# A change to a kernel

A Trainium2 kernel in raw Bass. Each change is traced through the code before it is run; then its result is given, and at the end why.

## The inputs

The reference program's inputs, by name, type and shape:

~~~text
x: float32 [100000, 64]
src: int32 [25000]
dst: int32 [25000]
edge_attr_64: float32 [25000, 64]
L0_gnn_gate_w: float32 [128, 1]
L0_gnn_gate_b: float32 [1]
L1_gnn_W1: float32 [64, 128]
L1_gnn_as1: float32 [2, 64]
L1_gnn_ad1: float32 [2, 64]
L1_gnn_b1: float32 [128]
L1_gnn_W2: float32 [128, 128]
L1_gnn_as2: float32 [2, 64]
L1_gnn_ad2: float32 [2, 64]
L1_gnn_b2: float32 [64]
L2_gnn_beta: float32 [1]
L3_gnn_Wl: float32 [64, 64]
L3_gnn_bl: float32 [64]
L3_gnn_Wn: float32 [64, 64]
L3_gnn_bn: float32 [64]
~~~

## The kernel

This version passes the check below. Parts that the changes do not touch are left out, as marked.

~~~python
from contextlib import ExitStack
import concourse.bass as bass
from concourse import mybir
F32 = mybir.dt.float32
I32 = mybir.dt.int32
BF16 = mybir.dt.bfloat16
ALU = mybir.AluOpType
ACT = mybir.ActivationFunctionType
# ... lines 9 to 14 stand in the diff
NC = 8
SPLIT = 112
ROWS_DONE = 2 * 16
U = 2
EPS = 1e-5
LINKS_OF_ALSO = 2
START = (20, 40)
GROUPS = (0, 10, 18, 22, 24, 25)
W1ROW, W2ROW = D + 5, 2 * D + 4
NW = W2ROW + 4 + D
SORT = 32768
FAR = 1 << 20
# ... lines 27 to 29 left out
        self.eng, self.sem, self.base, self.n = eng, sem, 0, 0
# ... lines 31 to 35 left out
    before = chain.n if chain else 0
# ... lines 37 to 46 left out
        chain.base, chain.n = 0, total + (chunks // 2 - 1) * per
# ... lines 48 to 60 left out
    before = chain.n if chain else 0
# ... lines 62 to 79 left out
def build(nc, x, src, dst, edge_attr, gate_w, gate_b, W1, as1, ad1, b1, W2, as2, ad2, b2, beta, Wl, bl, Wn, bn, out):
    ctx = ExitStack()
    with ctx:
        def sb(name, shape, dt=F32):
            return ctx.enter_context(nc.sbuf_tensor(name, shape, dt))
        def sem(name):
            return ctx.enter_context(nc.semaphore(name))
        def sems(names):
            return [sem(n) for n in names.split()]
# ... lines 89 to 96 left out
        heads_w = sb("heads_w", [128, W2ROW])
# ... lines 98 to 103 left out
        h2_bias = sb("h2_bias", [3, 3 * W2ROW], BF16)
        ones3 = sb("ones3", [3, 128], BF16)
        bias_parts = [sb(f"bias_parts{n}", [1, 3, w], BF16) for n, w in enumerate((D, D, W2ROW))]
        piece = sb("bias_part", [1, W2ROW], BF16)
        rest = sb("bias_rest", [1, W2ROW])
        wa_pair = sb("wa_pair", [128, 8])
        att1 = sb("att1", [128, 4, D])
        att2 = sb("att2", [128, 4, D])
        att_tmp = sb("att_tmp", [128, 4, D])
# ... lines 113 to 119 stand in the diff
        b2_row = sb("b2_row", [1, D])
        b2_all = sb("b2_all", [P, D])
        bn_row = sb("bn_row", [1, D])
        bn_all = sb("bn_all", [P, D])
# ... lines 124 to 129 left out
        s_v, s_g = sems("s_v s_g")
        v = Chain(nc.vector, s_v)
        pool = Chain(nc.gpsimd, s_g)
        X1 = nc.dram_tensor("x1_rows", [ROWS, W1ROW], F32).ap()
        H2 = nc.dram_tensor("h2_rows", [ROWS, W2ROW], F32).ap()
        X2 = nc.dram_tensor("x2_rows", [ROWS, D], F32).ap()
        X3 = nc.dram_tensor("x3_rows", [ROWS, D], F32).ap()
        NORM = nc.dram_tensor("norm_rows", [NODES, 2], F32).ap()
        PLACES = nc.dram_tensor("edge_places", [2, EDGES], I32).ap()
        EP = nc.dram_tensor("edge_projections", [EDGES, D], F32).ap()
# ... lines 140 to 155 stand in the diff
            for j in cols:
                g.indirect_dma_start(out=to[:, j, :] if len(to.shape) == 3 else to[:, j:j + 1], out_offset=None, in_=table,
                                     in_offset=bass.IndirectOffsetOnAxis(ap=idx[:, j:j + 1], axis=0)).then_inc(done, 16)
        bounds = {}
# ... lines 160 to 163 left out
        def scatter(g, table, frm, idx, cols, done):
            for j in range(cols):
                g.indirect_dma_start(out=table, out_offset=bass.IndirectOffsetOnAxis(ap=idx[:, j:j + 1], axis=0),
                                     in_=frm[:, j, :] if len(frm.shape) == 3 else frm[:, j:j + 1], in_offset=None,
# ... lines 168 to 174 stand in the diff
            (att1[:, 0:2, :], as1.unsqueeze(0).to_broadcast([128, H, D])),
            (att1[:, 2:4, :], ad1.unsqueeze(0).to_broadcast([128, H, D])),
            (att2[:, 0:2, :], as2.unsqueeze(0).to_broadcast([128, H, D])),
            (att2[:, 2:4, :], ad2.unsqueeze(0).to_broadcast([128, H, D])),
# ... lines 179 to 181 left out
            (gw[:, :, :], gate_w.rearrange("(s f) o -> o s f", s=2).to_broadcast([P, 2, D])),
            (gb[:, :], gate_b.unsqueeze(0).to_broadcast([P, 1])),
            (beta_all[:, :], beta.unsqueeze(0).to_broadcast([P, 1])),
        ]
# ... lines 186 to 191 stand in the diff
                    sp.dma_start(to, frm).then_inc(s_w, 16)
                sp.wait_ge(s_made, 1)
                for h in range(2):
                    half = slice(h * D, h * D + D)
                    sp.dma_start(wl_diag[half, half], Wl).then_inc(s_wd, 16)
                    sp.dma_start(wn_diag[half, half], Wn).then_inc(s_wd, 16)
                sp.wait_ge(s_made, 2)
                sp.dma_start(node_w[D:D + 1, :], bias_row[:, :]).then_inc(s_wd, 16)
                for h in range(2):
                    half = slice(h * D, h * D + D)
                    sp.dma_start(wn_pair[half, half], out_w[:, :]).then_inc(s_wd, 16)
                for to, frm, times, width in ((wn_bias, bias_parts[0], NC, D), (wl_bias, bias_parts[1], NC, D), (h2_bias, bias_parts[2], 3, W2ROW)):
                    for k in range(3):
                        sp.dma_start(to[k:k + 1, :].rearrange("o (c f) -> o c f", f=width),
                                     frm[:, k].unsqueeze(1).to_broadcast([1, times, width])).then_inc(s_wd, 16)
                sp.wait_ge(s_wd, (4 + 1 + 2 + 9) * 16)
            @block.gpsimd
            def _(g):
                pool.link(g.memset(ident[:, :], 0.0))
                pool.link(g.affine_select(out=ident[:, :], in_=ident[:, :], compare_op=ALU.not_equal, fill=1.0,
                                          base=0, pattern=[[-1, 128]], channel_multiplier=1))
# ... lines 213 to 221 stand in the diff
                dve.wait_ge(s_w, 16 * len(loads))
                for k in range(4):
                    part = slice((k % H) * D, (k % H) * D + D)
                    v.link(dve.tensor_tensor(att_tmp[:, k, :], w1_dup[:, part], att1[:, k, :], ALU.mult))
# ... lines 226 to 235 left out
                dve.wait_ge(s_mixp, 1)
# ... lines 237 to 240 left out
                done.then_inc(s_w1sb, 1)
                dve.wait_ge(s_mixp, 2)
# ... lines 243 to 246 left out
                y_cols = slice(W2ROW + 4, NW)
                v.link(dve.tensor_copy(heads_w[:, :], bank[3][:, 0:W2ROW]))
                v.link(dve.tensor_copy(node_w[0:D, 0:W2ROW], bank[1][0:D, 0:W2ROW]))
                v.link(dve.tensor_copy(node_w[0:D, W2ROW:W2ROW + 4], wa[0:D, :]))
# ... lines 251 to 255 left out
                v.link(dve.tensor_copy(bias_row[:, 0:W2ROW], bank[2][0:1, 0:W2ROW]))
                v.link(dve.tensor_tensor(bias_row[:, y_cols], bank[2][0:1, W2ROW:W2ROW + D], b2_row[:, :], ALU.add))
# ... lines 258 to 260 left out
                for row, to, w in ((bn_row, bias_parts[0], D), (bl_row, bias_parts[1], D), (bias_row, bias_parts[2], W2ROW)):
                    v.link(dve.tensor_copy(rest[:, 0:w], row[:, 0:w]))
# ... lines 263 to 266 left out
                for u in range(U):
                    dve.memset(x1_in[u][:, :, D:D + 1], 1.0)
                    done = dve.memset(r_x1[u][:, :, D:D + 1], 1.0)
                done.then_inc(s_made, 1)
            @block.tensor
            def _(pe):
                pe.wait_ge(s_w, 16 * len(loads))
                pe.wait_ge(s_const, 1)
                pe.transpose(bank[0][:, 0:D], w1_dup[0:D, :], ident[0:D, 0:D]).then_inc(s_mixp, 1)
                pe.wait_ge(s_w1sb, 1)
                pe.matmul(bank[3][:, 0:W2ROW], w1_t_diag[:, :], w2_ext[:, :], start=True, stop=True)
                for rows, w in ((bank[1][0:D, :], w1_t[:, :]), (bank[2][0:1, :], b1_col[:, :])):
                    pe.matmul(rows[:, 0:W2ROW], w, w2_ext[:, :], start=True, stop=True)
                    done = pe.matmul(rows[:, W2ROW:W2ROW + D], w, w2_mean[:, :], start=True, stop=True)
# ... lines 281 to 289 stand in the diff
        n_var2, n_sd2, n_r2 = ([sb(f"n_{n}{u}", [P, NC]) for u in range(U)] for n in ("var2", "sd2", "r2"))
        e_dup = [sb(f"e_dup{u}", [P, NC, 2, D]) for u in range(U)]
        NCH = NJ // NC
        def phase(name, names, double=""):
# ... lines 294 to 298 left out
        def wide(t, width=D):
            return t.unsqueeze(2).to_broadcast([P, t.shape[1], width])
# ... lines 301 to 306 left out
        def h2_slot(c):
            return bank[4 + c // 3][0:P, c % 3 * W2ROW:c % 3 * W2ROW + W2ROW]
# ... lines 309 to 311 left out
        def node_rows(t, i, u, width):
            return t.rearrange("(p j) f -> p (j f)", p=P)[:, bass.ds((2 * i + u) * NC * width, NC * width)]
# ... lines 314 to 326 left out
        def nodes_sp(sp):
            def load(i, u):
                rows_dma(sp, flat(n_in[u][:, :, :]), node_rows(x, i, u, D), sn.loaded[u])
            def store(i):
                for u in range(U):
                    sp.wait_ge(sn.terms, 4 * i + 2 * u + 2)
                    rows_dma(sp, node_rows(X1[EDGES:ROWS], i, u, W1ROW), flat(r_x1[u][:, :, :]), sn.x1_out[u])
                    sp.wait_ge(sn.row, 4 * i + 2 * u + 2)
# ... lines 335 to 357 left out
        def nodes_dve(dve, gate_dots):
            def body(i, a, b, c):
                j, k = i - 1, i - 2
                if b:
                    for u in range(U):
                        dve.wait_ge(sn.squares, 2 * j + u + 1)
                        dve.tensor_reduce(n_var[u][:, :], n_sq[u][:, :, :], AX, ALU.add).then_inc(sn.var, 1)
                if c:
                    for u in range(U):
                        if not is_at(i, 2):
                            dve.wait_ge(sn.x1_out[u], ROWS_DONE * k)
                        dve.tensor_copy(r_x1[u][:, :, 0:D], x1_in[u][:, :, 0:D]).then_inc(sn.x1_rows, 1)
                if b:
                    for u in range(U):
# ... lines 372 to 376 left out
                        dve.tensor_tensor(x1_in[u][:, :, 0:D], n_c[u][:, :, :], wide(n_r[u][:, :]), ALU.mult).then_inc(sn.x1, 1)
                if a:
                    for u in range(U):
# ... lines 380 to 382 left out
                        dve.tensor_tensor(n_c[u][:, :, :], n_in[u][:, :, :], wide(n_mean[u][:, :]), ALU.add).then_inc(sn.centred, 1)
                if c:
                    for u in range(U):
                        dve.wait_ge(sn.squares2, 4 * k + 2 * u + 2)
                        dve.tensor_reduce(n_var2[u][:, :], n_out[u][:, :, :], AX, ALU.add).then_inc(sn.var2, 1)
                    for u in range(U):
# ... lines 389 to 392 left out
                        dve.wait_ge(sn.row, 4 * k + 2 * u + 2)
                        dve.tensor_tensor(r_x2[u][:, :, :], e_dup[u][:, :, 0, :], wide(n_r2[u][:, :]), ALU.mult).then_inc(sn.x2, 1)
            skewed3(nc.vector, NPAIRS, body, v, J // NC, lambda i: gate_dots(dve, i))
        def nodes_act(act):
            def body(i, a, b, c):
# ... lines 398 to 402 left out
                for u in range(U):
                    if c:
                        act.wait_ge(sn.x1_rows, 2 * k + u + 1)
                        for h in range(2):
                            act.wait_ge(sn.product, 4 * k + 2 * u + h + 1)
                            y = product[h][:, :, :, W2ROW + 4:NW]
                            nc.scalar.copy(half(r_x1[u][:, :, D + 1:W1ROW], h), product[h][:, :, :, W2ROW:W2ROW + 4]).then_inc(sn.terms, 1)
                            nc.scalar.activation(half(n_out[u][:, :, :], h), y, ACT.Square, scale=D ** -0.5).then_inc(sn.squares2, 1)
# ... lines 411 to 414 left out
                            nc.scalar.copy(half(r_h2[u][:, :, :], h), product[h][:, :, :, 0:W2ROW]).then_inc(sn.row, 1)
# ... lines 416 to 418 left out
                if a:
                    for u in range(U):
                        act.wait_ge(sn.centred, 2 * i + u + 1)
                        nc.scalar.activation(flat(n_sq[u][:, :, :]), flat(n_c[u][:, :, :]), ACT.Square, scale=D ** -0.5).then_inc(sn.squares, 1)
# ... lines 423 to 427 left out
        def nodes_pe(pe):
            def body(i, a, b, c):
                j, k = i - 1, i - 2
                for u in range(U):
                    if c:
                        pe.wait_ge(sn.turned_sb, 2 * k + u + 1)
                        for h in range(2):
                            if u or not is_at(i, 2):
                                pe.wait_ge(sn.row, 4 * k - 1 + 2 * u + h)
                            for n in range(NC // 2):
                                at = (h * NC // 2 + n) * P
# ... lines 439 to 447 left out
        def x3_sp(sp):
# ... lines 449 to 454 left out
            with nc.sync.Fori(1, X3CH // 2) as i:
                for u in range(U):
                    sp.wait_ge(sx3.x3, 2 * i - 1 + u)
                    load(i, u)
                    store(i - 1, u)
            for u in range(U):
                sp.wait_ge(sx3.x3, X3CH - 2 + u)
# ... lines 462 to 464 left out
            sp.wait_ge(sx3.x3, X3CH)
# ... lines 466 to 469 left out
        def x3_dve(dve):
            def body(i, us):
                for u in us:
                    dve.wait_ge(sx3.squares, turn(i, 1, 0, u, us))
                    dve.tensor_reduce(n_var[u][:, :], n_sq[u][:, :, :], AX, ALU.add).then_inc(sx3.var, 1)
                for u in us:
# ... lines 476 to 479 left out
                    dve.tensor_tensor(n_out[u][:, :, :], r_x2[u][:, :, :], wide(n_r[u][:, :]), ALU.mult).then_inc(sx3.x3, 1)
            pairs(nc.vector, X3CH, body, v)
        def x3_act(act):
            def body(i, us):
                for u in us:
                    act.wait_ge(sx3.loaded[u], ROWS_DONE * i + ROWS_DONE)
                    nc.scalar.activation(flat(n_sq[u][:, :, :]), flat(r_x2[u][:, :, :]), ACT.Square, scale=D ** -0.5).then_inc(sx3.squares, 1)
# ... lines 487 to 493 left out
        def out_sp(sp, part):
# ... lines 495 to 497 left out
            def store(i, u):
                sp.wait_ge(so.row, 2 * i + u + 1)
# ... lines 500 to 539 left out
        def out_act(act, part):
            start, end = part
            def body(i, a, b):
# ... lines 543 to 548 left out
                if b:
                    for u in range(U):
                        act.wait_ge(so.y, 2 * i - 1 + u)
                        nc.scalar.activation(flat(n_sq[u][:, :, :]), bank[2 + u][0:P, :], ACT.Square, scale=D ** -0.5).then_inc(so.squares, 1)
                        if not is_at(i, 1):
                            act.wait_ge(so.row, 2 * i - 3 + u)
# ... lines 555 to 559 left out
        def out_dve(dve, part):
            start, end = part
            def body(i, us):
                for u in us:
                    dve.wait_ge(so.squares, turn(i, 1, 0, u, us))
                    dve.tensor_reduce(n_var[u][:, :], n_sq[u][:, :, :], AX, ALU.add).then_inc(so.var, 1)
                for u in us:
                    dve.wait_ge(so.dev, turn(i, 1, 0, u, us))
                    v.link(dve.reciprocal(n_r[u][:, :], n_sd[u][:, :]))
                    if not is_first(i):
                        dve.wait_ge(so.stored[u], ROWS_DONE * i)
# ... lines 571 to 587 stand in the diff
        cross_in = sb("cross_in", [128, 128])
        crossed = sb("crossed", [128, P + 1])
        carry_in, ends = sb("carry_in", [P, 2]), sb("ends", [P, 2])
        carry_rows = [sb(f"carry_rows{h}", [P, D]) for h in range(2)]
        s_tin, s_tout = sems("s_tin s_tout")
        crossings = {"dve": 0, "pe": 0}
        ECH = J // NC
        def chunk(t, i, u):
            return t[:, bass.ds((2 * i + u) * NC, NC)] if len(t.shape) == 2 else t[:, bass.ds((2 * i + u) * NC, NC), :]
        def tall(row):
            return row[:, :].unsqueeze(1).to_broadcast([P, NC, D])
# ... lines 599 to 614 left out
        def transpose_pe(pe, frm, rows, cols):
            crossings["pe"] += 1
            pe.wait_ge(s_tin, crossings["pe"])
            pe.transpose(bank[0][0:cols, 0:rows], frm, ident[0:rows, 0:rows]).then_inc(s_tout, 1)
# ... lines 619 to 649 left out
        def over_segments(dve, kind, ws):
# ... lines 651 to 663 left out
            at, n = 0 if kind == "hold" else J - 1, len(ws)
# ... lines 665 to 692 left out
        s_sl, s_sio, s_sfill, s_sst, s_sorted = sems("s_sl s_sio s_sfill s_sst s_sorted")
        s_stin, s_stout = sems("s_stin s_stout")
# ... lines 695 to 721 left out
        def sort_fill_dve(dve):
            dve.memset(di_srt[:, :], 0)
            dve.memset(ki_srt[:, :], FAR).then_inc(s_sfill, 1)
# ... lines 725 to 784 left out
        s_idx, s_pre, s_deg, s_sd, s_ninit, s_places, s_placed = sems("s_idx s_pre s_deg s_sd s_ninit s_places s_placed")
        def load_order(sp, keys, done):
            sp.dma_start(key_i[:, :], edges_of(keys)).then_inc(done, 16)
            sp.dma_start(prev_i[1:P, :], keys[J - 1:EDGES - 1].rearrange("(p j) -> p j", j=J)).then_inc(done, 16)
            sp.dma_start(prev_i[0:1, 1:J], keys[0:J - 1].unsqueeze(0)).then_inc(done, 16)
            sp.dma_start(next_i[0:P - 1, :], keys[1:EDGES - J + 1].rearrange("(p j) -> p j", j=J)).then_inc(done, 16)
            sp.dma_start(next_i[P - 1:P, 0:J - 1], keys[EDGES - J + 1:EDGES].unsqueeze(0)).then_inc(done, 16)
        def order_dve(dve):
            dve.tensor_copy(key[:, :], key_i[:, :])
            dve.tensor_copy(key_prev[:, :], prev_i[:, :])
            v.link(dve.tensor_copy(key_next[:, :], next_i[:, :]))
            segments_dve(dve)
        def last_only(dve, to, tmp):
            v.link(dve.tensor_scalar(tmp, more[:, :], float(FAR), None, ALU.mult))
            v.link(dve.tensor_tensor(tmp, key[:, :], tmp, ALU.add))
            v.link(dve.tensor_copy(to, tmp))
        with nc.Block() as block:
            @block.gpsimd
# ... lines 803 to 809 stand in the diff
                load_order(sp, dst, s_idx)
                sp.wait_ge(s_pre, 2)
                sp.wait_ge(s_places, 1)
                sp.dma_start(NORM.rearrange("(p j) a -> p j a", p=P), fill).then_inc(s_ninit, 16)
# ... lines 814 to 819 stand in the diff
                v.link(dve.memset(norm_d[:, :], 1.0))
                dve.wait_ge(s_idx, 5 * 16)
                order_dve(dve)
                over_segments(dve, "sum", [norm_d[:, :]])
                v.link(dve.tensor_scalar(norm_d[:, :], norm_d[:, :], 1.0, None, ALU.max))
                dve.tensor_copy(norm_s[:, :], norm_d[:, :]).then_inc(s_deg, 1)
                dve.wait_ge(s_sd, 1)
                v.link(dve.reciprocal(norm_d[:, :], norm_s[:, :]))
                dve.wait_ge(s_places, 2)
                v.link(dve.tensor_copy(heads[1][:, :], norm_place[:, :, 1].bitcast(I32)))
                over_segments(dve, "hold", [norm_d[:, :], heads[1][:, :]])
                dve.tensor_copy(norm_place[:, :, 0], norm_d[:, :])
                dve.tensor_copy(dst_place_i[:, :], heads[1][:, :])
                last_only(dve, scat_i[:, :], heads[0][:, :])
            @block.scalar
            def _(act):
                act.wait_ge(s_deg, 1)
                nc.scalar.activation(norm_s[:, :], norm_s[:, :], ACT.Sqrt).then_inc(s_sd, 1)
# ... lines 838 to 842 left out
        s_gn, s_sn = sems("s_gn s_sn")
        def gate_dots(dve, i):
            dve.wait_ge(s_gx, 2 * ALL)
            products = ((e_dup[0], xd, 0, heads[0]), (e_dup[1], xs, 1, heads[1]))
            cols = bass.ds(i * NC, NC)
            for tmp, rows, k, _ in products:
                done = dve.tensor_tensor(tmp[:, :, 1, :], rows[:, cols, :], gw[:, k, :].unsqueeze(1).to_broadcast([P, NC, D]), ALU.mult)
            v.link(done)
            for tmp, _, _, to in products:
                done = dve.tensor_reduce(to[:, cols], tmp[:, :, 1, :], AX, ALU.add)
            v.link(done)
# ... lines 854 to 864 stand in the diff
            def _(sp):
                nodes_sp(sp)
            @block.vector
# ... lines 868 to 875 left out
        def edge_rows(t, i, u, width):
            return t.rearrange("(p j) f -> p (j f)", p=P)[:, bass.ds((2 * i + u) * NC * width, NC * width)]
        def centre_dve(dve, s, i, us):
            for u in us:
                v.link(dve.tensor_reduce(n_mean[u][:, :], n_in[u][:, :, :], AX, ALU.add))
                v.link(dve.tensor_scalar(n_mean[u][:, :], n_mean[u][:, :], -1.0 / D, None, ALU.mult))
                dve.tensor_tensor(n_c[u][:, :, :], n_in[u][:, :, :], wide(n_mean[u][:, :]), ALU.add).then_inc(s.centred, 1)
        def deviation_dve(dve, s, i, us, r=0, rounds=1):
            for u in us:
                dve.wait_ge(s.squares, turn(i, rounds, r, u, us))
                dve.tensor_reduce(n_var[u][:, :], n_sq[u][:, :, :], AX, ALU.add).then_inc(s.var, 1)
# ... lines 887 to 906 left out
        def scatter_pass(s, parts):
            def program(g):
                def body(i, us):
                    for rows_ready, table, rows, idx, done in parts:
                        for u in us:
                            g.wait_ge(rows_ready, turn(i, 1, 0, u, us))
                            scatter(g, table, rows[u], idx[:, (2 * i + u) * NC:(2 * i + u + 1) * NC], NC, done[u])
                for i in range((ECH + 1) // 2):
                    body(i, range(min(U, ECH - 2 * i)))
                for _, _, _, _, done in parts:
                    for u in range(U):
                        g.wait_ge(done[u], 16 * NC * ((ECH + 1 - u) // 2))
            return program
        sp_ = phase("proj", "turned turned_sb y row", "loaded stored")
        def project_sp(sp):
            def body(i, us):
# ... lines 923 to 926 left out
                for u in us:
                    sp.wait_ge(sp_.row, turn(i, 1, 0, u, us))
# ... lines 929 to 933 left out
        def project_pe(pe):
            def body(i, us):
                for u in us:
# ... lines 937 to 939 left out
                    transpose_pairs(pe, n_in[u], bank[4 + u]).then_inc(sp_.turned, 1)
                for u in us:
                    pe.wait_ge(sp_.turned_sb, turn(i, 1, 0, u, us))
                    if not is_first(i):
                        pe.wait_ge(sp_.row, 2 * i - 1 + u)
# ... lines 945 to 947 left out
        def project_act(act):
            def body(i, us):
# ... lines 950 to 952 left out
                for u in us:
# ... lines 954 to 956 left out
                    nc.scalar.copy(flat(n_out[u][:, :, :]), bank[2 + u][0:P, :]).then_inc(sp_.row, 1)
            pairs(nc.scalar, ECH, body)
        s0 = phase("gate", "tanh_in tanh centred squares var dev x1 turned turned_sb terms row", "stored")
        with nc.Block() as block:
            @block.vector
            def _(dve):
                dve.tensor_tensor(heads[0][:, :], heads[0][:, :], heads[1][:, :], ALU.add).then_inc(s0.tanh_in, 1)
                dve.tensor_copy(src_place_i[:, :], norm_place_src[:, :, 1].bitcast(I32)).then_inc(s_places, 1)
# ... lines 965 to 969 left out
                def body(i, us):
# ... lines 971 to 977 left out
                    for u in us:
# ... lines 979 to 982 left out
                        dve.tensor_copy(r_x1[u][:, :, 0:D], n_c[u][:, :, :]).then_inc(s0.x1, 1)
                pairs(nc.vector, ECH, body, v)
            @block.scalar
            def _(act):
                act.wait_ge(s0.tanh_in, 1)
                nc.scalar.activation(heads[0][:, :], heads[0][:, :], ACT.Tanh, bias=gb[:, :]).then_inc(s0.tanh, 1)
                def body(i, us):
# ... lines 990 to 993 left out
                    for u in us:
# ... lines 995 to 997 left out
                        nc.scalar.copy(r_x1[u][:, :, D + 1:W1ROW], terms).then_inc(s0.row, 1)
                pairs(nc.scalar, ECH, body)
            @block.tensor
            def _(pe):
                carry_pe(pe, D, "sum")
                def body(i, us):
                    for u in us:
                        pe.wait_ge(s0.x1, turn(i, 1, 0, u, us))
                        transpose_pairs(pe, n_c[u], bank[u]).then_inc(s0.turned, 1)
                    for u in us:
                        pe.wait_ge(s0.turned_sb, turn(i, 1, 0, u, us))
                        if not is_first(i):
                            pe.wait_ge(s0.row, 2 * i - 1 + u)
# ... lines 1011 to 1014 left out
            def store_pass(sp, s, table, rows, width):
                def body(i, us):
                    for u in us:
                        sp.wait_ge(s.row, turn(i, 1, 0, u, us))
# ... lines 1019 to 1029 left out
        def attention_dve(dve, s, rows, at):
# ... lines 1031 to 1036 left out
            dve.wait_ge(s.gathered, ALL)
# ... lines 1038 to 1068 left out
        s1 = phase("att1", "gathered logits exps x turned turned_sb h2 row", "loaded stored")
        xa, vb = rows_of(0, W1ROW), rows_of(J * W1ROW, D)
        turned_pair = [[t[:, :] for t in n_t], [o1_t[:, b, :] for b in range(2)]]
        SHARE = 2 * J // 5
        GPSIMD_COLS, VECTOR_COLS = slice(0, SHARE), slice(SHARE, J)
        s_shared = sem("s_shared")
        def weigh1(eng, chain, at):
            chain.link(eng.tensor_tensor(vb[:, at, :], xa[:, at, 0:D], wide(heads[1][:, at]), ALU.mult))
            return eng.tensor_tensor(xa[:, at, 0:D], xa[:, at, 0:D], wide(heads[0][:, at]), ALU.mult)
        def weigh2(eng, chain, at):
            for h in range(H):
                part = ha[:, at, h * D:h * D + D]
                chain.link(eng.tensor_tensor(part, part, wide(heads[h][:, at]), ALU.mult))
            return eng.tensor_tensor(ha[:, at, 0:D], ha[:, at, 0:D], ha[:, at, D:2 * D], ALU.add)
        def weigh3(eng, chain, at):
            return eng.tensor_tensor(xc[:, at, :], xc[:, at, :], wide(heads[0][:, at]), ALU.mult)
        with nc.Block() as block:
# ... lines 1086 to 1092 stand in the diff
            @block.vector
            def _(dve):
                sort_fill_dve(dve)
                sort_start_dve(dve)
                sort_dve(dve, PARTS[0], held[0], held[1])
                attention_dve(dve, s1, xa, D + 1)
                v.link(weigh1(dve, v, VECTOR_COLS))
                dve.wait_ge(s_shared, 1)
                sums = (xa[:, :, 0:D], vb)
                for h in range(H):
                    sum_rows_dve(dve, sums[h], carry_rows[h])
                def body(i, us):
                    for u in us:
                        dve.wait_ge(s1.loaded[u], ROWS_DONE * i + ROWS_DONE)
                        if not is_first(i):
                            dve.wait_ge(s1.turned, 2 * i - 1 + u)
                        for h in range(H):
                            tmp = (n_sq, n_in)[h][u][:, :, :]
                            v.link(dve.tensor_tensor(tmp, r_x1[u][:, :, 0:D], wide(chunk(selfs[h], i, u)), ALU.mult))
                            add_carry(dve, n_out[u][:, :, :], sums[h], carry_rows[h], i, u, n_c[u][:, :, :])
                            v.link(dve.tensor_tensor(tmp, tmp, n_out[u][:, :, :], ALU.add))
                            done = dve.tensor_tensor(e_dup[u][:, :, h, :], tmp, wide(chunk(dens[h], i, u)), ALU.mult)
                        done.then_inc(s1.x, 1)
                pairs(nc.vector, ECH, body, v)
            @block.tensor
            def _(pe):
# ... lines 1119 to 1122 left out
                def body(i, us):
                    for u in us:
                        pe.wait_ge(s1.x, turn(i, 1, 0, u, us))
                        if not is_first(i):
                            pe.wait_ge(s1.turned_sb, 2 * i - 1 + u)
                        for c in range(NC):
                            done = pe.transpose(bank[2 * u + c // 4][:, c % 4 * P:(c % 4 + 1) * P], e_dup[u][:, c, :, :].rearrange("p h f -> p (h f)"), ident[0:P, 0:P])
                        done.then_inc(s1.turned, 1)
                    for u in us:
                        pe.wait_ge(s1.turned_sb, turn(i, 1, 0, u, us))
                        if u or not is_first(i):
                            pe.wait_ge(s1.row, 2 * i + u)
                        for c in range(NC):
                            if c % 3 == 0:
                                cols = min(3, NC - c) * W2ROW
# ... lines 1138 to 1140 left out
                        done.then_inc(s1.h2, 1)
                pairs(nc.tensor, ECH, body)
            @block.scalar
            def _(act):
                attention_act(act, s1)
                def body(i, us):
                    for u in us:
                        act.wait_ge(s1.turned, turn(i, 1, 0, u, us))
                        for b in range(2):
                            done = nc.scalar.copy(turned_pair[u][b], bank[2 * u + b][:, 0:NC // 2 * P])
                        done.then_inc(s1.turned_sb, 1)
                    for u in us:
                        act.wait_ge(s1.h2, turn(i, 1, 0, u, us))
                        if not is_first(i):
                            act.wait_ge(s1.stored[u], ROWS_DONE * i)
                        for b, cols in enumerate((3, 3, 2)):
                            at = bank[4 + b][0:P, 0:cols * W2ROW]
                            nc.scalar.copy(own4[:, bass.ds((2 * i + u) * NC + 3 * b, cols), :], at.rearrange("p (c w) -> p c w", w=W2ROW)[:, :, 2 * D:W2ROW])
                            done = nc.scalar.copy(flat(r_h2[u][:, 3 * b:3 * b + cols, :]), at)
                        done.then_inc(s1.row, 1)
                pairs(nc.scalar, ECH, body)
            @block.sync
            def _(sp):
                sort_sp(sp)
                def load(i, u):
                    rows_dma(sp, flat(r_x1[u][:, :, :]), edge_rows(X1[0:EDGES], i, u, W1ROW), s1.loaded[u])
                def store(i, u):
                    sp.wait_ge(s1.row, 2 * i + u + 1)
                    rows_dma(sp, edge_rows(H2[0:EDGES], i, u, W2ROW), flat(r_h2[u][:, :, :]), s1.stored[u])
                def body(i, ahead):
                    for u in range(ahead):
                        sp.wait_ge(s1.x, 2 * i + u + 1)
# ... lines 1173 to 1182 left out
                for u in range(U):
                    sp.wait_ge(s1.stored[u], ROWS_DONE * ((ECH + 1 - u) // 2))
        s2 = phase("att2", "gathered logits exps weights centred squares var dev row", "loaded stored")
        ha = rows_of(0, W2ROW)
# ... lines 1187 to 1193 stand in the diff
            @block.vector
            def _(dve):
                sort_resume_dve(dve)
                sort_dve(dve, PARTS[1], ki_srt, di_srt)
                attention_dve(dve, s2, ha, 2 * D)
# ... lines 1199 to 1202 left out
                for h in range(H):
                    dve.scalar_tensor_tensor(heads[h][:, :], heads[h][:, :], 1.0 / H, dens[h][:, :], ALU.mult, ALU.mult).then_inc(s2.weights, 1)
                dve.wait_ge(s2.weights, H)
                v.link(weigh2(dve, v, VECTOR_COLS))
                dve.wait_ge(s_shared, 2)
                sum_rows_dve(dve, ha[:, :, 0:D], carry_rows[0])
                def body(i, us):
                    for u in us:
                        dve.wait_ge(s2.loaded[u], 2 * ROWS_DONE * i + 2 * ROWS_DONE)
                        y = n_in[u][:, :, :]
                        v.link(dve.tensor_tensor(y, r_h2[u][:, :, 0:D], wide(chunk(selfs[0], i, u)), ALU.mult))
                        v.link(dve.tensor_tensor(n_c[u][:, :, :], r_h2[u][:, :, D:2 * D], wide(chunk(selfs[1], i, u)), ALU.mult))
                        v.link(dve.tensor_tensor(y, y, n_c[u][:, :, :], ALU.add))
                        add_carry(dve, n_out[u][:, :, :], ha[:, :, 0:D], carry_rows[0], i, u, n_sq[u][:, :, :])
                        v.link(dve.tensor_tensor(y, y, n_out[u][:, :, :], ALU.add))
                        v.link(dve.tensor_tensor(y, y, r_x1[u][:, :, 0:D], ALU.add))
                        v.link(dve.tensor_tensor(y, y, tall(b2_all), ALU.add))
                    centre_dve(dve, s2, i, us)
                    deviation_dve(dve, s2, i, us)
                    for u in us:
                        inverse_dve(dve, s2, i, us, u)
                        if not is_first(i):
                            dve.wait_ge(s2.stored[u], ROWS_DONE * i)
                        dve.tensor_tensor(r_x2[u][:, :, :], n_c[u][:, :, :], wide(n_r[u][:, :]), ALU.mult).then_inc(s2.row, 1)
# ... lines 1227 to 1241 left out
            def _(sp):
# ... lines 1243 to 1247 left out
                def store(i, u):
                    sp.wait_ge(s2.row, 2 * i + u + 1)
                    rows_dma(sp, edge_rows(X2[0:EDGES], i, u, D), flat(r_x2[u][:, :, :]), s2.stored[u])
                def body(i, ahead):
                    for u in range(ahead):
                        sp.wait_ge(s2.centred, 2 * i + u + 1)
# ... lines 1254 to 1263 left out
                for u in range(U):
                    sp.wait_ge(s2.stored[u], ROWS_DONE * ((ECH + 1 - u) // 2))
        s3 = phase("cos", "ordered outside norms roots logits exps centred squares var dev x3", "scattered")
        groups = list(zip(GROUPS, GROUPS[1:]))
        s3_got = [sem(f"s_cos_got{n}") for n in range(len(groups))]
        xr, xc = rows_of(0, D), rows_of(J * D, D)
        col_i = norm_s[:, :].bitcast(I32)
        with nc.Block() as block:
            @block.sync
            def _(sp):
                sp.wait_ge(s3.outside, 1)
                load_order(sp, SORTED[0, 0:EDGES], s3.ordered)
                sp.dma_start(col_i, edges_of(SORTED[1, 0:EDGES])).then_inc(s3.ordered, 16)
                x3_sp(sp)
            @block.gpsimd
            def _(g):
# ... lines 1280 to 1293 stand in the diff
                dve.memset(next_i[:, :], -1).then_inc(s3.outside, 1)
                dve.wait_ge(s3.ordered, 6 * 16)
                order_dve(dve)
                last_only(dve, src_scat_i[:, :], heads[0][:, :])
                x3_dve(dve)
                for n, (start, end) in enumerate(groups):
                    dve.wait_ge(s3_got[n], 2 * 16 * NC * (end - start))
                    dots_dve(dve, ((n_sq[0], xr, xr, tops[0]), (n_sq[1], xc, xc, tops[1]), (n_in[0], xr, xc, heads[0])),
                             (start, end))
                dve.tensor_copy(dens[0][:, :], tops[0][:, :]).then_inc(s3.norms, 1)
                dve.wait_ge(s3.roots, 1)
                for t in tops:
# ... lines 1306 to 1308 left out
                v.link(dve.tensor_copy(tops[0][:, :], heads[0][:, :]))
                over_segments(dve, "max", [tops[0][:, :]])
                over_segments(dve, "hold", [tops[0][:, :]])
                dve.tensor_tensor(heads[0][:, :], heads[0][:, :], tops[0][:, :], ALU.subtract).then_inc(s3.logits, 1)
                dve.wait_ge(s3.exps, 1)
# ... lines 1314 to 1319 left out
                sum_rows_dve(dve, xc, carry_rows[0])
                x3_stored(dve)
                def body(i, us):
# ... lines 1323 to 1328 left out
                    for u in us:
                        inverse_dve(dve, s3, i, us, u)
                        if not is_first(i):
                            dve.wait_ge(s3.scattered[u], 16 * NC * i)
                        dve.tensor_tensor(r_x3[u][:, :, :], n_c[u][:, :, :], wide(n_r[u][:, :]), ALU.mult).then_inc(s3.x3, 1)
# ... lines 1334 to 1342 left out
            def _(act):
                x3_act(act)
                act.wait_ge(s3.norms, 1)
                for t in tops:
                    done = nc.scalar.activation(t[:, :], t[:, :], ACT.Sqrt, bias=eps8[0:P, :])
                done.then_inc(s3.roots, 1)
                act.wait_ge(s3.logits, 1)
                nc.scalar.activation(heads[0][:, :], heads[0][:, :], ACT.Exp).then_inc(s3.exps, 1)
                pairs(nc.scalar, ECH, lambda i, us: deviation_act(act, s3, i, us))
        s4 = phase("msg", "ordered outside gathered gathered_dst msg sum_turned sum_turned_sb y x centred squares var dev row", "loaded scattered")
        with nc.Block() as block:
            @block.sync
            def _(sp):
                sp.wait_ge(s4.outside, 1)
                load_order(sp, dst, s4.ordered)
                out_sp(sp, outs[0])
                def body(i, us):
                    for u in us:
                        if not is_first(i):
                            sp.wait_ge(s4.msg, 2 * i - 1 + u)
                        rows_dma(sp, flat(n_in[u][:, :, :]), edge_rows(EP, i, u, D), s4.loaded[u])
                pairs(nc.sync, ECH, body)
# ... lines 1365 to 1375 stand in the diff
                dve.memset(next_i[:, :], -1).then_inc(s4.outside, 1)
                dve.wait_ge(s4.ordered, 5 * 16)
                order_dve(dve)
                out_dve(dve, outs[0])
                dve.wait_ge(s4.gathered, ALL)
                def message(i, us):
                    for u in us:
                        dve.wait_ge(s4.loaded[u], ROWS_DONE * i + ROWS_DONE)
                        v.link(dve.tensor_tensor(n_sq[u][:, :, :], n_in[u][:, :, :], chunk(xs, i, u), ALU.add))
                        dve.tensor_scalar(chunk(xs, i, u), n_sq[u][:, :, :], 0.0, None, ALU.max).then_inc(s4.msg, 1)
                pairs(nc.vector, ECH, message, v)
                dve.wait_ge(s4.msg, ECH)
                sum_rows_dve(dve, xs, carry_rows[0])
                out_stored(dve, outs[0])
                out_dve(dve, outs[1])
                dve.wait_ge(s4.gathered_dst, ALL)
                out_stored(dve, outs[1])
                def body(i, us):
                    for u in us:
                        add_carry(dve, n_c[u][:, :, :], xs, carry_rows[0], i, u, n_sq[u][:, :, :])
                        dve.tensor_tensor(n_in[u][:, :, :], n_c[u][:, :, :], chunk(xd, i, u), ALU.add).then_inc(s4.x, 1)
                    for u in us:
                        dve.wait_ge(s4.y, turn(i, 1, 0, u, us))
                        v.link(dve.tensor_tensor(n_in[u][:, :, :], cols3(bank[2 + u][0:P, :]), chunk(xd, i, u), ALU.add))
                        v.link(dve.tensor_tensor(n_in[u][:, :, :], n_in[u][:, :, :], tall(bn_all), ALU.add))
                    centre_dve(dve, s4, i, us)
                    deviation_dve(dve, s4, i, us)
                    for u in us:
                        inverse_dve(dve, s4, i, us, u)
                        if not is_first(i):
                            dve.wait_ge(s4.scattered[u], 16 * NC * i)
                        dve.tensor_tensor(n_out[u][:, :, :], n_c[u][:, :, :], wide(n_r[u][:, :]), ALU.mult).then_inc(s4.row, 1)
                pairs(nc.vector, ECH, body, v)
            @block.tensor
            def _(pe):
# ... lines 1411 to 1416 left out
                def body(i, us):
                    for u in us:
                        pe.wait_ge(s4.x, turn(i, 1, 0, u, us))
                        transpose_pairs(pe, n_in[u], bank[4 + u]).then_inc(s4.sum_turned, 1)
                    for u in us:
                        pe.wait_ge(s4.sum_turned_sb, turn(i, 1, 0, u, us))
                        product_pairs(pe, u, wn_diag, bank[2 + u]).then_inc(s4.y, 1)
                pairs(nc.tensor, ECH, body)
            @block.scalar
            def _(act):
                out_act(act, outs[0])
                act.wait_ge(s4.msg, ECH)
                out_act(act, outs[1])
                def body(i, us):
                    for u in us:
                        act.wait_ge(s4.sum_turned, turn(i, 1, 0, u, us))
                        nc.scalar.copy(n_t[u][:, :], bank[4 + u][:, 0:NC // 2 * P]).then_inc(s4.sum_turned_sb, 1)
# ... lines 1434 to 1451 left out
~~~

## The check

Each version is built for the chip and then run in the instruction-level simulator with its race detector on. The run must end, and the outputs must be finite and agree with the reference within bounds. A version can fail by a data race, a semaphore race, a deadlock, NaN or inf, wrong values, a read of memory that it has not written, or a refusal by the build. The simulator fills memory that was never written with NaN and refuses most reads of bytes that still belong to an earlier tile. The race detector takes semaphore waits and drains, with what follows from them, as order. Queue order serves between TensorE's matmuls and transposes, except in the row-tile case below; on another engine it does not order a compute instruction's write after an earlier compute instruction's read, whatever the distance. It also counts as data races, when nothing orders them, two engines on one PSUM bank and 32-partition quadrant, reads included; two matmuls from different row tiles of one tiling mode into one bank and quadrant; and two Pool instructions in which different Q7 cores both read or both write the same 16 partitions, the cores being counted from each operand's start partition. A wait on an engine's compute instruction covers its earlier compute instructions. Most reads of SBUF or PSUM bytes last written under another tensor's name are refused, padding included.

## Change 1, to the kernel above

~~~diff
--- before.py
+++ after.py
@@ -9,6 +9,7 @@
 AX = mybir.AxisListType.X
 NODES, EDGES, D, H = 100000, 25000, 64, 2
 P = 125
+PALL = 128
 NJ = NODES // P
 ROWS = EDGES + NODES
 J = EDGES // P
@@ -113,7 +114,8 @@
         wn_diag = sb("wn_diag", [128, 128])
         wl_diag = sb("wl_diag", [128, 128])
         bias_row = sb("bias_row", [1, NW])
-        r_x1 = [sb(f"r_x1{u}", [P, NC, W1ROW]) for u in range(U)]
+        r_x1_all = [sb(f"r_x1{u}", [PALL, NC, W1ROW]) for u in range(U)]
+        r_x1 = [t[0:P] for t in r_x1_all]
         x_t = [sb(f"x_t{u}", [D + 1, NC * P]) for u in range(U)]
         row_mean = sb("row_mean", [128, 1])
         b1_col = sb("b1_col", [128, 1])
@@ -140,16 +142,27 @@
         SORTED = nc.dram_tensor("sorted_pairs", [2, SORT], I32).ap()
         def plane(name, dt=F32):
             return sb(name, [P, J], dt)
-        A = sb("edge_rows", [P, J * (W1ROW + D)])
-        def rows_of(at, width):
-            return A[:, at:at + J * width].rearrange("p (j w) -> p j w", w=width)
-        src_i, dst_i, scat_i, src_scat_i = plane("src_i", I32), plane("dst_i", I32), plane("scat_i", I32), plane("src_scat_i", I32)
+        def plane_all(name, dt=F32):
+            t = sb(name, [PALL, J], dt)
+            return t[0:PALL, :], t[0:P, :]
+        A = sb("edge_rows", [PALL, J * (W1ROW + D)])
+        def rows_of(at, width, parts=P):
+            return A[0:parts, at:at + J * width].rearrange("p (j w) -> p j w", w=width)
+        src_i_all, src_i = plane_all("src_i", I32)
+        dst_i_all, dst_i = plane_all("dst_i", I32)
+        scat_i_all, scat_i = plane_all("scat_i", I32)
+        src_scat_i_all, src_scat_i = plane_all("src_scat_i", I32)
+        key_i_all, key_i = plane_all("key_i", I32)
+        norm_d = plane("norm_d")
+        norm_s_all, norm_s = plane_all("norm_s")
+        xs_all, xd_all = rows_of(0, D, PALL), rows_of(J * D, D, PALL)
         xs, xd = rows_of(0, D), rows_of(J * D, D)
         own4 = sb("own4", [P, J, 4])
-        fill = A[:, J * D:J * D + 2 * NJ].rearrange("p (j a) -> p j a", a=2)
-        norm_place = A[:, 2 * J * D + NC * (D + 1):2 * J * D + NC * (D + 1) + 2 * J].rearrange("p (j a) -> p j a", a=2)
+        fill = A[0:P, J * D:J * D + 2 * NJ].rearrange("p (j a) -> p j a", a=2)
+        norm_place_all = A[:, 2 * J * D + NC * (D + 1):2 * J * D + NC * (D + 1) + 2 * J].rearrange("p (j a) -> p j a", a=2)
+        norm_place = norm_place_all[0:P, :, :]
         x1_in = [t[:, 0:NC * (D + 1)].rearrange("p (c f) -> p c f", f=D + 1)
-                 for t in (own4[:, :, :].rearrange("p j a -> p (j a)"), A[:, 2 * J * D:])]
+                 for t in (own4[:, :, :].rearrange("p j a -> p (j a)"), A[0:P, 2 * J * D:])]
         def edges_of(t):
             return t.rearrange("(p j) -> p j", p=P)
         def gather(g, to, table, idx, done, cols=range(J)):
@@ -168,7 +181,7 @@
                                      bounds_check=last_row(g, table.shape[0]), oob_is_err=False).then_inc(done, 16)
         ALL = 16 * J
         s_ends, s_gx = sems("s_ends s_gx")
-        s_made, s_const, s_w, s_wd, s_w1sb, s_mixp = sems("s_made s_const s_w s_wd s_w1sb s_mixp")
+        s_made, s_const, s_w, s_wd, s_w1sb, s_mixp, s_pads = sems("s_made s_const s_w s_wd s_w1sb s_mixp s_pads")
         loads = [
             (w1_dup[0:D, :], W1), (w1_dup[D:128, :], W1),
             (w2_ext[:, 0:128], W2), (out_w[0:D, :], Wn),
@@ -186,6 +199,7 @@
         with nc.Block() as block:
             @block.sync
             def _(sp):
+                sp.wait_ge(s_pads, 1)
                 sp.dma_start(src_i[:, :], edges_of(src)).then_inc(s_ends, 16)
                 sp.dma_start(dst_i[:, :], edges_of(dst)).then_inc(s_ends, 16)
                 for to, frm in loads:
@@ -213,9 +227,16 @@
                 g.memset(eps[:, :], EPS)
                 g.memset(eps8[:, :], 1e-8).then_inc(s_const, 1)
                 g.wait_ge(s_ends, 2 * 16)
-                gather(g, xs, x, src_i, s_gx, range(START[0]))
+                gather(g, xs_all, x, src_i_all, s_gx, range(START[0]))
             @block.vector
             def _(dve):
+                for t in (src_i_all, dst_i_all, key_i_all, norm_s_all.bitcast(I32)):
+                    done = dve.memset(t, 0)
+                done.then_inc(s_pads, 1)
+                for t in (scat_i_all, src_scat_i_all):
+                    dve.memset(t, FAR)
+                for t in r_x1_all:
+                    dve.memset(t[:, :, :], 0.0)
                 for t in (w1_t_diag, wl_diag, wa_pair, wn_pair):
                     dve.memset(t[:, :], 0.0)
                 dve.memset(wn_diag[:, :], 0.0).then_inc(s_made, 1)
@@ -281,9 +302,14 @@
                 done.then_inc(s_mixp, 1)
         def rowbuf(name, width, n=U):
             return [sb(f"{name}{u}", [P, NC, width]) for u in range(n)]
-        n_in, n_c, n_sq, n_out = rowbuf("n_in", D), rowbuf("n_c", D), rowbuf("n_sq", D), rowbuf("n_out", D)
-        r_h2, r_x2 = rowbuf("r_h2", W2ROW), rowbuf("r_x2", D)
-        r_x3 = r_x2
+        def rowbuf_all(name, width):
+            pair = [sb(f"{name}{u}", [PALL, NC, width]) for u in range(U)]
+            return pair, [t[0:P] for t in pair]
+        n_in, n_c, n_sq = rowbuf("n_in", D), rowbuf("n_c", D), rowbuf("n_sq", D)
+        n_out_all, n_out = rowbuf_all("n_out", D)
+        r_h2_all, r_h2 = rowbuf_all("r_h2", W2ROW)
+        r_x2_all, r_x2 = rowbuf_all("r_x2", D)
+        r_x3, r_x3_all = r_x2, r_x2_all
         n_t = [sb(f"n_t{u}", [128, NC // 2 * P]) for u in range(U)]
         o1_t = sb("o1_t", [128, 2, NC // 2 * P])
         n_mean, n_var, n_sd, n_r = ([sb(f"n_{n}{u}", [P, NC]) for u in range(U)] for n in ("mean", "var", "sd", "r"))
@@ -571,17 +597,18 @@
                     dve.wait_ge(so.copied, turn(i, 1, 0, u, us))
                     dve.tensor_tensor(n_out[u][:, :, :], e_dup[u][:, :, 0, :], wide(n_r[u][:, :]), ALU.mult).then_inc(so.row, 1)
             pairs(nc.vector, 2 * (end - start), lambda i, us: body(i + start, us), v)
-        src_place_i, dst_place_i = src_i, plane("dst_place_i", I32)
+        dst_place_i_all, dst_place_i = plane_all("dst_place_i", I32)
+        src_place_i, src_place_i_all = src_i, src_i_all
         key, key_prev, key_next = plane("key"), plane("key_prev"), plane("key_next")
-        key_i, prev_i, next_i = plane("key_i", I32), plane("prev_i", I32), plane("next_i", I32)
+        prev_i, next_i = plane("prev_i", I32), plane("next_i", I32)
         cont, last, more = plane("cont"), plane("last"), plane("more")
         reach_f, reach_r = plane("reach_f"), plane("reach_r")
         pen_f, pen_reach = plane("pen_f"), plane("pen_reach")
-        norm_d, norm_s = plane("norm_d"), plane("norm_s")
         heads = [plane(f"head{h}") for h in range(2)]
-        both_tops = sb("tops", [P, 2 * J])
-        tops = [both_tops[:, h * J:h * J + J] for h in range(2)]
-        norm_place_src = both_tops[:, :].rearrange("p (j a) -> p j a", a=2)
+        both_tops = sb("tops", [PALL, 2 * J])
+        tops = [both_tops[0:P, h * J:h * J + J] for h in range(2)]
+        norm_place_src_all = both_tops[:, :].rearrange("p (j a) -> p j a", a=2)
+        norm_place_src = norm_place_src_all[0:P, :, :]
         dens = [plane(f"den{h}") for h in range(2)]
         selfs = [plane(f"self{h}") for h in range(2)]
         pass_f_t, pen_f_t, pass_r_t = (sb(n, [128, P]) for n in ("pass_f_t", "pen_f_t", "pass_r_t"))
@@ -803,7 +830,7 @@
             def _(g):
                 g.iota(fill[:, :, 1].bitcast(I32), pattern=[[1, NJ]], base=EDGES, channel_multiplier=NJ).then_inc(s_places, 1)
                 g.iota(norm_place[:, :, 1].bitcast(I32), pattern=[[1, J]], base=0, channel_multiplier=J).then_inc(s_places, 1)
-                gather(g, xs, x, src_i, s_gx, range(START[0], START[1]))
+                gather(g, xs_all, x, src_i_all, s_gx, range(START[0], START[1]))
             @block.sync
             def _(sp):
                 sp.wait_ge(s_pre, 1)
@@ -814,6 +841,10 @@
                 sp.wait_ge(s_ninit, 16)
             @block.vector
             def _(dve):
+                for t in (*r_h2_all, *r_x2_all, *n_out_all):
+                    dve.memset(t[:, :, :], 0.0)
+                for t in (norm_place_all, dst_place_i_all):
+                    dve.memset(t, 0)
                 dve.memset(prev_i[:, :], -1)
                 dve.memset(next_i[:, :], -1).then_inc(s_pre, 1)
                 dve.memset(fill[:, :, 0], 1.0).then_inc(s_pre, 1)
@@ -854,11 +885,11 @@
         with nc.Block() as block:
             @block.gpsimd
             def _(g):
-                gather(g, xs, x, src_i, s_gx, range(START[1], J))
-                gather(g, xd, x, dst_i, s_gx)
-                scatter(g, NORM, norm_place, scat_i, J, s_sn)
+                gather(g, xs_all, x, src_i_all, s_gx, range(START[1], J))
+                gather(g, xd_all, x, dst_i_all, s_gx)
+                scatter(g, NORM, norm_place_all, scat_i_all, J, s_sn)
                 g.wait_ge(s_sn, ALL)
-                gather(g, norm_place_src, NORM, src_i, s_gn)
+                gather(g, norm_place_src_all, NORM, src_i_all, s_gn)
                 g.wait_ge(s_gx, 2 * ALL)
                 g.wait_ge(s_gn, ALL)
             @block.sync
@@ -1086,7 +1117,7 @@
             @block.gpsimd
             def _(g):
                 g.iota(gray_i[:, :], pattern=[[1, SF]], base=0, channel_multiplier=SF).then_inc(s_sio, 1)
-                gather(g, xa, X1, src_place_i, s1.gathered)
+                gather(g, rows_of(0, W1ROW, PALL), X1, src_place_i_all, s1.gathered)
                 g.wait_ge(s1.gathered, ALL)
                 g.wait_ge(s1.exps, 1)
                 weigh1(g, pool, GPSIMD_COLS).then_inc(s_shared, 1)
@@ -1187,7 +1218,7 @@
         with nc.Block() as block:
             @block.gpsimd
             def _(g):
-                gather(g, ha, H2, src_place_i, s2.gathered)
+                gather(g, rows_of(0, W2ROW, PALL), H2, src_place_i_all, s2.gathered)
                 g.wait_ge(s2.gathered, ALL)
                 g.wait_ge(s2.weights, H)
                 weigh2(g, pool, GPSIMD_COLS).then_inc(s_shared, 1)
@@ -1280,14 +1311,14 @@
                 g.wait_ge(s3.ordered, 6 * 16)
                 for n, (start, end) in enumerate(groups):
                     cols = range(start * NC, end * NC)
-                    gather(g, xr, X2, key_i, s3_got[n], cols)
-                    gather(g, xc, X2, col_i, s3_got[n], cols)
+                    gather(g, xs_all, X2, key_i_all, s3_got[n], cols)
+                    gather(g, xd_all, X2, norm_s_all.bitcast(I32), s3_got[n], cols)
                 for n, (start, end) in enumerate(groups):
                     g.wait_ge(s3_got[n], 2 * 16 * NC * (end - start))
                 g.wait_ge(s3.exps, 1)
                 weigh3(g, pool, GPSIMD_COLS).then_inc(s_shared, 1)
                 x3_stored(g)
-                scatter_pass(s3, [(s3.x3, X3, r_x3, src_scat_i, s3.scattered)])(g)
+                scatter_pass(s3, [(s3.x3, X3, r_x3_all, src_scat_i_all, s3.scattered)])(g)
             @block.vector
             def _(dve):
                 dve.memset(prev_i[:, :], -1)
@@ -1365,11 +1396,11 @@
                 out_sp(sp, outs[1])
             @block.gpsimd
             def _(g):
-                gather(g, xs, X3, src_place_i, s4.gathered)
-                gather(g, xd, X3, dst_place_i, s4.gathered_dst)
+                gather(g, xs_all, X3, src_place_i_all, s4.gathered)
+                gather(g, xd_all, X3, dst_place_i_all, s4.gathered_dst)
                 for part in outs:
                     out_stored(g, part)
-                scatter_pass(s4, [(s4.row, out, n_out, scat_i, s4.scattered)])(g)
+                scatter_pass(s4, [(s4.row, out, n_out_all, scat_i_all, s4.scattered)])(g)
             @block.vector
             def _(dve):
                 dve.memset(prev_i[:, :], -1)
~~~

### Trace

1. Hunks in order.
- Constant: `PALL = 128`.
- `r_x1_all` has 128 partitions, and `r_x1` is its first 125.
- `plane_all` gives 128-row and 125-row views of src_i, dst_i, scat_i, src_scat_i, key_i and norm_s. `A` becomes 128 rows. `xs_all`, `xd_all` and `norm_place_all` are added, and fill and x1_in[1] stay at P rows.
- New semaphore `s_pads`.
- Sync waits `s_pads` at its start.
- Block 1: the gather goes to `xs_all`, and DVE memsets index planes (0 or FAR) and r_x1_all.
- `rowbuf_all` for n_out, r_h2 and r_x2.
- dst_place_i and tops become 128 rows, and norm_place_src_all is added.
- Block 2: the gather is widened, and DVE memsets r_h2_all, r_x2_all, n_out_all, norm_place_all and dst_place_i_all.
- Later blocks: gathers and scatters take the `_all` views.

2. Space and shapes. The SBUF allocator reserves a tile's bytes on all 128 partitions already, so going from 125 to 128 rows adds none. `norm_d`, `norm_s` and `key_i` move earlier. With J = 25000/125 = 200 and W1ROW = 69, `A` is 200*133 = 26600 words wide. `norm_place_all` starts at 2*200*64 + 8*65 = 26120 and ends at 26520, inside A. `fill` covers 12800 to 14400. x1_in[1] covers 25600 to 26120 and ends where norm_place begins. No column overlap is new.

3. Is `s_pads` sound? The unpack lists seven names for seven semaphores. DVE does four memsets, over src_i_all, dst_i_all, key_i_all and norm_s_all as int32, and the last carries `done.then_inc(s_pads, 1)`. A wait on it covers the three before. Sync waits `sp.wait_ge(s_pads, 1)` before `sp.dma_start(src_i[:, :], ...)`, so memset then load is ordered. DVE waits for nothing before these memsets, so no cycle forms. There is one increment against one wait of 1.

4. Does the block 1 gather read written indices on rows 125 to 127? Pool waits `g.wait_ge(s_ends, 2 * 16)`, which follows the loads on sync, which follow `s_pads`. The pad rows of src_i_all hold 0, so row 0 of x is fetched three extra times for each column. A repeated source row is harmless in a gather, and each destination partition is named once. Columns 0 to 19 go to xs_all; nothing else printed in block 1 writes there.

5. r_x1_all is zeroed in block 1, and later in the same body comes `dve.memset(r_x1[u][:, :, D:D + 1], 1.0)`. Are the two writes ordered? Between them stand many `v.link(...)` calls, beginning with `v.link(dve.tensor_tensor(att_tmp[:, k, :], ...))`. The chain object holds an engine and a semaphore; its body is left out. Taken as increment and wait, a link covers the earlier DVE memsets. No other engine touches r_x1 in the printed lines of this block.

6. Scatter pads. `dve.memset(t, FAR)` fills scat_i_all and src_scat_i_all with 1048576, which is exact in fp32 and int32. Later `last_only` writes only rows 0 to 124. Rows 125 to 127 stay at FAR, past the 100000 rows of NORM and of out and the 125000 of X3. The scatter has `bounds_check=last_row(...)` and `oob_is_err=False`, so these rows are dropped. The duplicate-index hazard stated in the Trainium skill's page "DMA: Bandwidth & Descriptors" therefore does not hit on pads.

7. Block 2, the memsets one at a time. r_h2_all, r_x2_all and n_out_all: who else uses them in this block? The printed sync, scalar and pool lines use none of them, so nothing collides. dst_place_i_all: DVE alone writes it here, later with `dve.tensor_copy(dst_place_i[:, :], heads[1][:, :])`, after links. That one closes.

8. norm_place_all: `for t in (norm_place_all, dst_place_i_all): dve.memset(t, 0)`. The view spans partitions 0 to 127, columns 26120 to 26519 of A, both the `a = 0` and `a = 1` words. The Pool program of the same block is:
`g.iota(fill[:, :, 1].bitcast(I32), ...).then_inc(s_places, 1)`
`g.iota(norm_place[:, :, 1].bitcast(I32), ...).then_inc(s_places, 1)`
The second iota writes partitions 0 to 124, words 26121, 26123, ..., 26519. These are bytes that the DVE memset also writes. What orders them?

9. Pool side: nothing stands before the iotas in its body, no wait of any kind. DVE side: the memsets come first in its body, before `s_pre` is raised and before `dve.wait_ge(s_idx, 5 * 16)`. The first DVE wait touching Pool is `dve.wait_ge(s_places, 2)`, far after the memset; it orders iota before the later `tensor_copy(heads[1], norm_place[:, :, 1])`, but not iota against memset. Sync waits `s_pre` 2 and `s_places` 1, and Pool waits on neither. The block boundary comes before both instructions, so it separates neither from the other.

10. Could the order of work rescue it? DVE has six row-buffer memsets ahead: r_h2 is 8*W2ROW = 8*132 = 1056 words, twice, and r_x2 and n_out are 512 words each, twice. The memset of norm_place thus likely lands after the iota of 200 values per row, and would zero the place numbers 0, 1, 2, ... kept there. Then `heads[1]` would take zeros, and dst_place_i and the gathers after it would be wrong. With the race detector on, the unordered write pair is reported whichever lands first. The engines are independent processors with separate streams, as the Trainium skill's architecture page says.

11. Before the change, did DVE write norm_place in this block before `s_places`? Only `dve.tensor_copy(norm_place[:, :, 0], norm_d[:, :])`, which stands after the wait for 2 and takes the other words. So the conflict is new.

12. Remaining places. In block 3 the scatter reads norm_place_all rows 125 to 127, which hold the zeros, and FAR indices. norm_place_src_all is written by the gather with pad index 0. In the cosine block, key_i_all and norm_s_all pads hold 0, since norm_s is otherwise touched on 125 rows only. xs_all and xd_all cover the same columns as xr and xc. x3 scatter pads read r_x2_all zeros, and out scatter pads read n_out_all zeros. No earlier failure appears in block 1.

13. Forecast: the first fault should be in the second block, DVE's memset of norm_place_all against Pool's iota of norm_place[:, :, 1], two writes to the same SBUF bytes with no semaphore between them. It exists on every schedule. Wrong place numbers would be its consequence, but the detector should speak first.

Verdict before the run: it fails with a data race (chance of passing: 4 in 100).

### Result

The version failed with a data race.

~~~text
RaceCondition: Single-core race (core 0)
WRITE(edge_rows) without proper synchronization with prior op WRITE(edge_rows) which is Pool instruction #32, but this WRITE is only synchronized with Pool instructions through #29.
Prior Instruction I-346 :  PL Iota out=[dt.int32@edge_rows_set+26121:[[26600, 125], [2, 200]]] pattern=[[1, 200]] base=0 channel_multiplier=200  update:S[s_places]++1
Current Instruction I-427 : DVE Memset out=[dt.float32@edge_rows_set+26120:[[26600, 128], [1, 400]]] mode=Const constant=0 
~~~

## Trying a fix

Steps 8 and 9 found this fault. Current instruction I-427 is DVE's memset of `norm_place_all`, 400 words from 26120; prior I-346 is Pool's second iota, from 26121. The numbers #32 and #29 both count Pool instructions. Zeroing must precede the iota, which block 1 and its boundary supply.

~~~diff
--- before.py
+++ after.py
@@ -236,4 +236,5 @@
                 for t in (scat_i_all, src_scat_i_all):
                     dve.memset(t, FAR)
+                dve.memset(norm_place_all, 0)
                 for t in r_x1_all:
                     dve.memset(t[:, :, :], 0.0)
@@ -844,6 +845,5 @@
                 for t in (*r_h2_all, *r_x2_all, *n_out_all):
                     dve.memset(t[:, :, :], 0.0)
-                for t in (norm_place_all, dst_place_i_all):
-                    dve.memset(t, 0)
+                dve.memset(dst_place_i_all, 0)
                 dve.memset(prev_i[:, :], -1)
                 dve.memset(next_i[:, :], -1).then_inc(s_pre, 1)
~~~

The zeros now land in block 1, and the boundary orders them before both Pool's iota and DVE's later copy. In block 1 they touch words 26120 to 26519 of `A`, clear of the gather's words 0 to 1279 and of `x1_in[1]`, which ends at 26120. No semaphore count or space total changes. The remaining risk is a fault in a later block, or in left-out lines, that this early stop hid; it is moderate. Chance of passing: 77 in 100.

The patched version passed the check.

The run confirms that the zeros, placed in block 1 with its boundary before the iota, close the race and that no later fault was hidden for the simulator; the patched version was not run on a chip. The patch cures the fault and keeps every pad of the change. What it gives up is small: this memset now comes before the DVE memset that raises `s_made`.

## Why change 1 failed

The rule that decides the case, from the check and the message, is that two writes to the same bytes on different engines need an order between them, which waits or a block boundary can give. Here all 25000 words of the iota are written twice.

In the original kernel the iota stood too. No memset touched its words, and `dve.wait_ge(s_places, 2)` protected the later read.

A chip could be harmed too. The architecture page calls the engines independent processors and unsynced access a real hazard. A memset landing after the iota zeroes the place numbers that `heads[1]` takes (not run).

The trace in hindsight. The forecast was right, and steps 8 and 9 decided it. Recounted, 26120 = 2*200*64 + 8*65, the end at 26520, 1056 words per `r_h2` buffer and seven semaphore names all hold. Step 6 rests on a guess where it gives `out` 100000 rows, since its shape is not printed. Step 5 rests on the left-out body of `Chain`. Step 10's landing order was only an estimate; the message settles that the pair is unordered, not which write lands last. The pass of the patched version settles, for the simulator, the doubts about the pad rows.

To carry over. When padding a buffer adds a whole-tile memset, list every read and write of the bytes that the memset covers by other engines and DMAs in the same block. In this kernel, accesses to other bytes of `A` need no order against DVE's memset. Where the bytes overlap, order the memset before the writes whose data must stay, by waits or by putting it in a block that ends before they begin.
